# A change to a kernel

A Trainium2 kernel in raw Bass. Each change is traced through the code before it is run; then its result is given, and at the end why.

## The inputs

The reference program's inputs, by name, type and shape:

~~~text
L0_attn_x: float32 [4, 512, 256]
L0_attn_W_K: float32 [16, 128, 256]
L0_attn_W_Q: float32 [16, 128, 256]
L0_attn_W_V: float32 [16, 128, 256]
L0_attn_W_O: float32 [256, 2048]
L0_ffn_down_w: float32 [256, 128]
L0_ffn_down_b: float32 [128]
L0_ffn_up_w: float32 [128, 256]
L0_ffn_up_b: float32 [256]
L0_ffn_router_w: float32 [256, 8]
L0_ffn_router_b: float32 [8]
L0_ffn_shared_w1: float32 [128, 128]
L0_ffn_shared_b1: float32 [128]
L0_ffn_shared_w2: float32 [128, 128]
L0_ffn_shared_b2: float32 [128]
L0_ffn_core_w: float32 [256, 256]
L0_ffn_core_b: float32 [256]
L0_ffn_e0_w1: float32 [128, 128]
L0_ffn_e0_b1: float32 [128]
L0_ffn_e0_w2: float32 [128, 128]
L0_ffn_e0_b2: float32 [128]
L0_ffn_e1_w1: float32 [128, 256]
L0_ffn_e1_b1: float32 [256]
L0_ffn_e1_w2: float32 [256, 128]
L0_ffn_e1_b2: float32 [128]
L0_ffn_e2_w1: float32 [128, 384]
L0_ffn_e2_b1: float32 [384]
L0_ffn_e2_w2: float32 [384, 128]
L0_ffn_e2_b2: float32 [128]
L0_ffn_e3_w1: float32 [128, 512]
L0_ffn_e3_b1: float32 [512]
L0_ffn_e3_w2: float32 [512, 128]
L0_ffn_e3_b2: float32 [128]
L0_ffn_e4_w1: float32 [128, 128]
L0_ffn_e4_b1: float32 [128]
L0_ffn_e4_w2: float32 [128, 128]
L0_ffn_e4_b2: float32 [128]
L0_ffn_e5_w1: float32 [128, 256]
L0_ffn_e5_b1: float32 [256]
L0_ffn_e5_w2: float32 [256, 128]
L0_ffn_e5_b2: float32 [128]
L0_ffn_e6_w1: float32 [128, 384]
L0_ffn_e6_b1: float32 [384]
L0_ffn_e6_w2: float32 [384, 128]
L0_ffn_e6_b2: float32 [128]
L0_ffn_e7_w1: float32 [128, 512]
L0_ffn_e7_b1: float32 [512]
L0_ffn_e7_w2: float32 [512, 128]
L0_ffn_e7_b2: float32 [128]
L0_c: float32 [4, 256]
L0_wmod: float32 [256, 1536]
~~~

## The kernel

This version passes the check below. Parts that the changes do not touch are left out, as marked.

~~~python
from contextlib import ExitStack
import concourse.bass as bass
from concourse import mybir
F32 = mybir.dt.float32
F32R = mybir.dt.float32r
U32 = mybir.dt.uint32
ALU = mybir.AluOpType
ACT = mybir.ActivationFunctionType
AX = mybir.AxisListType
B, S, D, H, DH = 4, 512, 256, 16, 128
NU = B * H
NG = 4
HID = [128, 256, 384, 512, 128, 256, 384, 512]
NC = sum(HID) // 128
EXPERT = [e for e, h in enumerate(HID) for _ in range(h // 128)]
LAG = 3
EULER = 2.718281828459045
WARM = 56, 4, 24
INV = 1.0 / float(DH) ** 0.5
BIG = 3.0e38
F_W1, F_DOWN, F_CORE, F_SH1, F_SH2, F_UP, F_RT = 0, 2560, 2816, 3328, 3456, 3584, 3840
F_END = 3856
W2_END = NC * 128
C_ID, C_MASK, C_EXM, C_IOTA, C_COST, C_RB, C_ONE, C_END = 0, 128, 640, 800, 808, 816, 824, 832
B_DOWN, B_SH1, B_B1, B_SH2, B_END = 0, 1, 2, 22, 23
P_OFF = [0, 128, 384, 768]
S_AT = [(1, 0), (2, 256), (1, 128), (0, 0)]
S_ORDER = [(1, [0, 2]), (0, [3]), (2, [1])]
T_OFF = [0, 512, 1024, 896]
T_AT = [0, 0, 0, 384]
T_COLS = {0: (0, 512), 1: (512, 1024), 2: (1024, 1280)}
T_ORDER = [(2, [2]), (1, [1, 3]), (0, [0])]
def unit(u):
    return u // 16, (u % 16) // 4, u % 4
def attention_plan():
    pre, post = {}, {}
    fill = {}
    def put(where, i, *events):
        where.setdefault(i, []).extend(events)
    put(post, 0, ("mg",))
    put(post, 1, ("ms",))
    for b in (1, 2, 3):
        i = (0, 3, 6)[b - 1]
        fill[i] = [[("st", b, 0)], [("st", b, 1)], [("st", b, 2)], [("st", b, 3)]]
        fill[i + 1] = [[("nm", b, 0)], [("nm", b, 1)]]
        put(post, i + 1, ("h", b, 0))
        put(post, i + 1 + (b > 1), ("h", b, 1))
    for n in range(4, 16):
        put(pre, 16 * (n // 4 - 1) + 5 + 2 * (n % 4), ("wh", n))
    for n in range(16, 20):
        put(pre, 34 + n, ("wh", n))
    fill[20] = [[("d0", 0)], [("d0", 1)], [], [], [("d0", 2)]]
    for b in range(2):
        fill[54 + 4 * b] = [[("st", B + b, k)] for k in range(4)]
        fill[55 + 4 * b] = [[("nm", B + b, 0)], [("nm", B + b, 1)]]
        put(post, 55 + 4 * b, ("h2", b, 0))
        put(post, 56 + 4 * b, ("h2", b, 1))
        put(post, 57 + 4 * b, ("r", b))
    fill[58] = [[("rs", 0, 1), ("rs", 0, 2)]] + fill[58]
    put(post, 58, *[("rp", 0, c) for c in range(4)])
    fill[59] += [[], [("rs", 0, 3)], [("rs", 0, 4)]]
    fill[60] = [[("rs", 0, k)] for k in range(5, 10)]
    fill[61] = [[("rs", 0, k)] for k in range(10, 15)]
    put(post, 61, ("wt", 0))
    fill[62] = [[("st", 6, 0), ("st", 6, 1)], [("st", 6, 2)], [("st", 6, 3)], [("nm", 6, 0), ("nm", 6, 1)]]
    put(post, 63, ("wh", 20), ("h2", 2, 0), ("h2", 2, 1))
    plan = [("b1",), ("mod0",)] + [("st", 0, k) for k in range(4)] + [("silu",), ("wh", 0), ("wh", 1),
            ("nm", 0, 0), ("nm", 0, 1), ("mod",),
            ("h", 0, 0), ("h", 0, 1), ("q", 0), ("k", 0), ("wh", 2), ("S", 0), ("q", 1), ("k", 1), ("norm", 0), ("wh", 3),
            ("v", 0, 0), ("v", 0, 1), ("T", 0)]
    for i in range(NU):
        steps = list(fill.get(i, []))
        def add(*events):
            for ev in events:
                plan.append(ev)
                if steps and ev[0] in ("S", "q", "wo", "z", "v", "T"):
                    plan.extend(steps.pop(0))
        if i + 1 < NU:
            add(("S", i + 1))
        if i + 2 < NU:
            add(("q", i + 2), ("k", i + 2))
        if i + 1 < NU:
            add(("norm", i + 1))
        if i >= 2:
            add(("wo", i // 2 - 1, i % 2))
        add(*pre.get(i, []))
        add(("z", i))
        if i + 2 < NU:
            add(("v", i // 2 + 1, i % 2))
        if i + 1 < NU:
            add(("T", i + 1))
        plan += [ev for group in steps for ev in group]
        plan += post.get(i, [])
        if i + 2 == NU:
            plan.append(("dn", 0))
    return plan
def ffn_plan():
    last = NU // 2 - 1
    at = {}
    def put(t, j, *events):
        at.setdefault((t, j), []).extend(events)
    put(0, 0, ("rs", 1, 1), ("wh", 21))
    put(0, 1, ("rs", 1, 2), ("wo", last, 0))
    put(0, 2, ("wo", last, 1), ("wl", 0), ("wl", 1), ("wl", 2), ("wl", 3))
    put(0, 3, ("wh", 22))
    for c in range(3):
        put(0, 7 + c, ("dta", c))
    put(0, 10, ("dt",))
    for k, j in enumerate((5, 6, 7, 8)):
        put(0, j, ("st", 7, k))
    put(0, 10, ("nm", 7, 0))
    put(0, 11, ("nm", 7, 1))
    put(0, 12, ("h2", 3, 0))
    put(0, 13, ("h2", 3, 1), ("hs", 0, 0))
    put(0, 15, ("gx", 0, 0), ("hs", 0, 1))
    put(0, 17, ("gx", 0, 1))
    put(0, 18, ("dn", 1))
    put(1, 6, ("D", 0))
    for b, n in ((1, 7), (2, 28), (3, 49)):
        def at_(i, *events):
            put(*divmod(i, NC + 1), *events)
        if b > 1:
            at_(n, ("r", b))
            at_(n + 1, ("rs", b, 1), ("rs", b, 2))
        for c in range(4):
            at_(n + 2 + 2 * c, ("rp", b, c))
        for k in range(3, 15):
            at_(n + 10 + (k - 3) // 3, ("rs", b, k))
        at_(n + 14, ("wt", b))
    for t in range(1, B):
        put(t, 2, ("D", t), ("xb", t - 1))
        put(t, 6, ("o", t - 1), ("hs", t, 0))
        put(t, 8, ("gx", t, 0), ("hs", t, 1), ("up", t - 1, 0))
        put(t, 10, ("gx", t, 1), ("up", t - 1, 1))
        if t + 1 < B:
            put(t, 17, ("dn", t + 1))
    put(B - 1, 18, ("xb", B - 1))
    chunks = B * (NC + 1)
    plan, later = [], []
    for n in range(chunks + LAG):
        if n < chunks:
            plan.append(("w1", n))
        if n >= LAG:
            plan.append(("w2", n - LAG))
        plan += at.get(divmod(n, NC + 1), [])
        if n >= LAG and EXP_OF(n - LAG) != EXP_OF(n - LAG + 1):
            t, e = EXP_OF(n - LAG)
            plan.append(("acc", t, e))
            if e and 8 * t + e + 3 < 8 * B:
                later.append(8 * t + e + 3)
        while later and (later[0] < 8 or ("wt", later[0] // 8) in plan):
            plan.append(("wl", later.pop(0)))
    plan += [("o", B - 1), ("up", B - 1, 0), ("up", B - 1, 1)]
    return plan
def EXP_OF(n):
    t, j = divmod(n, NC + 1)
    return t, (0 if j == 0 else 1 + EXPERT[j - 1])
MISC = {"h": True, "q": True, "k": True, "v": True, "z": True, "wo": False, "h2": True, "r": False,
        "dn": True, "up": False, "wt": False, "D": False, "mg": False, "ms": False, "dt": False}
BY_V = (0, 21, 22)
OWN = [("acc", B - 1, 8)]
def build(nc, x, ct, wmod, wat, wfa, wfb, cst, bcol, b2, ub, cb, out, scr, scw):
    plan = attention_plan() + ffn_plan()
    use, rd = {}, {}
    for ev in plan:
        if ev[0] in MISC:
            use[ev] = len(use)
            if MISC[ev[0]]:
                rd[ev] = len(rd)
    accs = [ev for ev in plan if ev[0] in ("acc",)]
    acc_no = {ev[1:]: n for n, ev in enumerate(accs)}
    last_chunk = {}
    first_chunk = {}
    for n in range(B * (NC + 1)):
        last_chunk[EXP_OF(n)] = n
        first_chunk.setdefault(EXP_OF(n), n)
    wo_before = {}
    for ev in plan:
        if ev[0] in ("h", "h2"):
            wo_before[ev] = sum(1 for w in plan[:plan.index(ev)] if w[0] == "wo")
    with ExitStack() as ctx:
        def sb(name, cols, dt=F32, parts=128):
            return ctx.enter_context(nc.sbuf_tensor(name, [parts, cols], dt))
        def sem(name):
            return ctx.enter_context(nc.semaphore(name))
        hh, hl = sb("hh", 4096, F32R), sb("hl", 4096, F32R)
        W = [sb("W0", 8192, F32R), sb("W1", 8192, F32R)]
        X = sb("X", 4096)
        tmp = sb("tmp", 1024)
        fb = sb("fb", 1024)
        stage = sb("stage", 2048)
        cc = sb("cc", C_END)
        gab = sb("gab", 2048)
        bc = sb("bc", B_END)
        rows = sb("rows", 128 + 1024, parts=8)
        oub = sb("oub", 256)
        modt = sb("modt", 32)
        sil = sb("sil", 24)
        mv = sb("mv", 8 + 24)
        rs = sb("rs", 16)
        sm = sb("sm", 4)
        nb = sb("nb", 4)
        ri = sb("ri", 4)
        wg = sb("wg", 128)
        rt = sb("rt", 256)
        ebase = sb("ebase", 32)
        ru = sb("ru", 32, U32)
        g0 = sb("g0", 20 + 160 + 8)
        Dz = sb("Dz", 128, mybir.dt.bfloat16)
        Dm = sb("Dm", 128, parts=8)
        g0z = sb("g0z", 320, F32R)
        with ExitStack() as att:
            def sa(name, cols, dt=F32):
                return att.enter_context(nc.sbuf_tensor(name, [128, cols], dt))
# ... lines 215 to 218 left out
            PB = sa("PB", 1280)
# ... lines 220 to 227 left out
        PS = [ctx.enter_context(nc.psum_tensor(f"S{n}", [128, 512], F32)) for n in range(3)]
        PT = [ctx.enter_context(nc.psum_tensor(f"T{n}", [128, 512], F32)) for n in range(2)] + [PS[2]]
        M = [ctx.enter_context(nc.psum_tensor(f"M{n}", [128, 512], F32)) for n in range(3)]
# ... lines 231 to 254 left out
        s_fin, s_out = sem("s_fin"), sem("s_out")
        def bank(ev):
            return M[use[ev] % 3]
        def hT(b, k):
            s = slice(b * 1024 + k * 512, b * 1024 + k * 512 + 512)
            return hh[:, s], hl[:, s]
        def hTc(b, k, c):
            s = slice(b * 1024 + k * 512 + c * 128, b * 1024 + k * 512 + c * 128 + 128)
            return hh[:, s], hl[:, s]
        def wt(slot, at, n):
            return W[slot][:, at:at + n], W[slot][:, 4096 + at:4096 + at + n]
        def zs(h):
            return zt[:, h * 1024:h * 1024 + 512], zt[:, h * 1024 + 512:h * 1024 + 1024]
        def u_at(t):
            o = (t % 2) * 1024
            return ur[:, o:o + 512], ur[:, o + 512:o + 1024]
        def gx_at(t, k):
            o = (t % 2) * 1024 + k * 512
            return gxh[:, o:o + 512], gxl[:, o:o + 512]
        def u32(t):
            return stage[:, 512:1024] if t else u0[:]
        def acc_at(t):
            return stage[:, 1024 + (t % 2) * 512:1536 + (t % 2) * 512]
        def Gs(n):
            o = (n % 4) * 1024
            return Gr[:, o:o + 512], Gr[:, o + 512:o + 1024]
        def wb_at(i):
            o = (i % 2) * 512
            return (gab if i % 4 < 2 else tmp)[:, o:o + 512]
        def wT(t):
            return rows[0:8, 128 + (t % 2) * 512:640 + (t % 2) * 512]
        def xn_at(ev):
            return stage[:, 0:1024] if ev[:2] == ("h2", 3) else tmp[:]
        def lane(pair, a, n):
            return pair[0][:, a:a + n], pair[1][:, a:a + n]
        def piece(n):
            if n < 16:
                return wat[n // 4][:, (n % 4) * 1024:(n % 4) * 1024 + 1024], (n // 4) % 2, (n % 4) * 1024, 1024
            if n < 20:
                a = (n - 16) * 1024
                w = min(1024, F_END - a)
                return wfa[:, a:a + w], 0, a, w
            a = (n - 20) * 1024
            w = min(1024, W2_END - a)
            return wfb[:, a:a + w], 1, a, w
        def piece_after(n):
            if n < 8:
                return None
            if n < 20:
                return ("wo", 8 * (n // 4) - 9, 1)
            return ("v", NU // 2 - 1, 1)
        block = ctx.enter_context(nc.Block())
        @block.sync
        def _(sp):
            def load(n):
                src, _, _, w = piece(n)
                sp.dma_start(stage[:, (n % 2) * 1024:(n % 2) * 1024 + w], src).then_inc(s_st[n % 2], 16)
            def load_x(b):
                sp.dma_start(X[:, b * 1024:b * 1024 + 1024], x[:, b * 1024:b * 1024 + 1024]).then_inc(s_x[b], 16)
# ... lines 314 to 318 left out
            for ev in plan:
                if ev[0] == "ms":
                    sp.wait_ge(mf, use[ev] + 1)
                    load_x(2)
                    load_x(3)
                elif ev[0] == "wh":
                    n = ev[1]
                    if n == 2:
                        sp.dma_start(X[:, 2048:4096], wmod[:, 1024:3072]).then_inc(s_wm2, 16)
                        load_x(1)
                    if n + 2 < 23:
                        sp.wait_ge(s_wl, n) if n else sp.wait_ge(s_wd, 1)
                        load(n + 2)
                elif ev[0] == "wt":
                    t = ev[1]
                    sp.wait_ge(me, use[ev] + 1)
                    sp.dma_start(scw[8 * t:8 * t + 8, :], wT(t)).then_inc(s_ws[t], 16)
                elif ev[0] == "wl":
                    i = ev[1]
                    sp.wait_ge(s_ws[i // 8], 16)
                    if i < 2:
                        sp.wait_ge(me, use[("wo", NU // 2 - 1, 1)] + 1)
                    elif i < 4:
                        sp.wait_ge(mf, use[("h2", 2, 1)] + 1)
                    else:
                        sp.wait_ge(s_ac, acc_no[divmod(i - 4, 8)[0], (i - 4) % 8 + 1] + 1)
                    sp.dma_start(wb_at(i), scw[i:i + 1, :].broadcast_to([128, 512])).then_inc(s_wb[i % 4], 16)
                elif ev[0] == "up" and (ev[2] == 1 or ev[1] == B - 1):
                    _, t, c = ev
                    sp.wait_ge(s_fin, 2 * t + c + 1)
# ... lines 349 to 352 left out
        def _(pool):
            pool.memset(rs[:, 12:16], -0.5).then_inc(s_mh, 1)
            pool.memset(ebase[:], float(EULER)).then_inc(s_mh, 1)
            pool.dma_start(bc[:], bcol).then_inc(s_bc, 16)
# ... lines 357 to 360 left out
            for ev in plan:
                if ev[0] == "st" and ev[2] == 3:
                    if ln_no == 0:
                        pool.wait_ge(s_mh, 2)
                    pool.wait_ge(s_ve, ln_no + 1)
                    pool.tensor_tensor(rs[:, 4:8], rs[:, 0:4], rs[:, 12:16], ALU.pow).then_inc(s_r0, 1)
                    ln_no += 1
                if ev[0] == "mg":
# ... lines 369 to 385 left out
                    pool.dma_start(gab[:], flat.broadcast_to([128, 2048])).then_inc(s_g, 16)
                if ev[0] == "acc" and ev[2] > 0 and ev not in OWN:
                    _, t, e = ev
                    i = 8 * t + e - 1
                    pool.wait_ge(s_ac, acc_no[(t, e)] + 1)
                    pool.wait_ge(s_pa, i) if i else None
                    pool.tensor_tensor(acc_at(t), acc_at(t), prod[:, (i % 2) * 512:(i % 2) * 512 + 512],
                                       ALU.add).then_inc(s_pa, 1)
                if ev[0] == "rp" or (ev[0] == "rs" and ev[2] == 9):
                    pool.wait_ge(s_rt, 15 * ev[1] + (3 if ev[0] == "rp" else 10))
                    if ev[0] == "rp":
# ... lines 397 to 399 left out
                    pool.tensor_tensor(dst, ebase[:, 0:w], src, ALU.pow).then_inc(s_le, 1)
                if ev[0] == "wh" and ev[1] not in BY_V:
                    n = ev[1]
                    _, slot, a, w = piece(n)
                    hi, lo = wt(slot, a, w)
                    pool.wait_ge(s_wh, n + 1)
                    pool.tensor_tensor(lo, stage[:, (n % 2) * 1024:(n % 2) * 1024 + w], hi.bitcast(F32),
                                       ALU.subtract).then_inc(s_wl, 1)
                if ev[0] == "wo":
                    _, p, c2 = ev
                    a = unit(2 * p)[1] * 1024 + c2 * 512
# ... lines 411 to 413 left out
                    pool.tensor_tensor(X[:, a:a + 512], X[:, a:a + 512], fb[:, c2 * 512:c2 * 512 + 512],
                                       ALU.add).then_inc(s_y, 1)
                if ev[0] == "hs":
                    _, t, k = ev
                    pool.wait_ge(me, use[("h2", t, 1)] + 1)
                    pool.wait_ge(mf, use[("h2", 3, 1)] + 1)
                    a, l = hT(t, k)
                    pool.wait_ge(s_xg, 2 * t + k)
                    pool.tensor_tensor(stage[:, 0:512], a.bitcast(F32), l.bitcast(F32), ALU.add).then_inc(s_hs, 1)
                if ev[0] == "xb":
# ... lines 424 to 433 left out
                    pool.tensor_tensor(y, y, gg.broadcast_to([128, 4, 256]), ALU.add).then_inc(s_xb, 1)
                if ev[0] == "up" and ev[1] < B - 1:
                    _, t, c = ev
                    y = X[:, t * 1024 + c * 512:t * 1024 + c * 512 + 512]
# ... lines 438 to 441 left out
        def _(act):
# ... lines 443 to 445 left out
            def exps(u, ns):
                for n in ns:
                    bk, chunks = S_ORDER[n]
                    act.wait_ge(s_M, 3 * u + n + 1)
                    if u > 0 and n == 0:
                        act.wait_ge(s_N, u)
                    for i in chunks:
                        w = 128 * (i + 1)
                        a = S_AT[i][1]
                        ins = act.activation(PB[:, P_OFF[i]:P_OFF[i] + w], PS[bk][:, a:a + w], ACT.Exp,
                                             bias=nb[:, i:i + 1], scale=-1.0, accum_out=sm[:, i:i + 1])
                    ins.then_inc(s_E, 1)
            for ev in plan:
# ... lines 459 to 462 left out
                elif kind == "b1":
                    act.wait_ge(s_bc, 16)
                    act.activation(g0[:, 0:20], bc[:, B_B1:B_B1 + 20], ACT.Gelu).then_inc(s_g0, 1)
                elif kind == "wh":
                    n = ev[1]
                    _, slot, a, w = piece(n)
                    act.wait_ge(s_st[n % 2], 16 * (n // 2 + 1))
                    if piece_after(n):
                        act.wait_ge(mf, use[piece_after(n)] + 1)
                    act.copy(wt(slot, a, w)[0], stage[:, (n % 2) * 1024:(n % 2) * 1024 + w]).then_inc(s_wh, 1)
                elif kind in ("h", "h2"):
                    _, b, k = ev
                    o = 0 if kind == "h" else 16
# ... lines 476 to 484 left out
                    if ev[:2] != ("h", 0):
                        act.activation(fb[:, 512 * k:512 * k + 512], bank(ev)[:], ACT.Identity, bias=bias,
                                       scale=scale).then_inc(s_v, 1)
                    act.activation(hT(b, k)[0], bank(ev)[:], ACT.Identity, bias=bias, scale=scale).then_inc(mh, 1)
                elif kind == "norm":
                    u = ev[1]
# ... lines 491 to 493 left out
                elif kind in ("q", "k", "v", "z"):
# ... lines 495 to 502 left out
                    else:
                        dst = zs(ev[1] % 4)[0]
                    act.copy(dst, bank(ev)[:]).then_inc(mh, 1)
                    if kind == "q" and ev[1] >= 2:
                        exps(ev[1] - 1, [1, 2])
                elif kind == "S":
                    u = ev[1]
                    exps(u, [0] if 1 <= u < NU - 1 else [0, 1, 2])
                elif kind == "T":
                    u = ev[1]
                    for n, (bk, _) in enumerate(T_ORDER):
                        a, z = T_COLS[bk]
                        act.wait_ge(s_T, 3 * u + n + 1)
                        act.copy(pth[:, a:z], PT[bk][:, 0:z - a]).then_inc(s_ph, 1)
                elif kind == "dn":
                    t = ev[1]
                    act.wait_ge(mf, use[ev] + 1)
                    if t == 0:
                        act.wait_ge(s_T, 3 * NU)
                    else:
                        act.wait_ge(s_xl, 2 * t)
                    act.activation(u32(t), bank(ev)[:], ACT.Gelu,
                                   bias=bc[:, B_DOWN:B_DOWN + 1]).then_inc(s_v, 1)
                    act.activation(u_at(t)[0], bank(ev)[:], ACT.Gelu,
                                   bias=bc[:, B_DOWN:B_DOWN + 1]).then_inc(mh, 1)
                elif kind == "gx":
                    _, t, k = ev
                    if k:
                        act.wait_ge(s_xl, 2 * t + 1)
                    elif t:
                        act.wait_ge(me, use[("dn", t)] + 1)
                    if t >= 2:
                        act.wait_ge(mf, use[("up", t - 2, 1)] + 1)
# ... lines 536 to 548 left out
        def _(pe):
            def mm3(o, lhs, rhs, start, stop, **kw):
                pe.matmul(o, lhs[0], rhs[0], start=start, stop=False, **kw)
                pe.matmul(o, lhs[0], rhs[1], start=False, stop=False, **kw)
                return pe.matmul(o, lhs[1], rhs[0], start=False, stop=stop, **kw)
            pe.wait_ge(s_z, 1)
            def warm(n):
                for _ in range(n):
                    pe.matmul(PT[0][:, 0:128], Dz[:], Dz[:], start=True, stop=True)
            warm(WARM[0])
            ln_no = 0
            for ev in plan:
                kind = ev[0]
                if kind in MISC:
                    m = use[ev]
                    o = bank(ev)
                    if m >= 3:
                        pe.wait_ge(me, m - 2)
                if kind == "wh" and ev[1] == 2:
                    warm(WARM[2])
                elif kind == "mod":
# ... lines 570 to 585 left out
                elif kind == "ms":
# ... lines 587 to 590 left out
                    ins.then_inc(mf, 1)
                elif kind in ("h", "h2"):
                    _, b, k = ev
                    if k == 0:
# ... lines 595 to 602 left out
                elif kind in ("q", "k"):
# ... lines 604 to 609 left out
                    for k in range(2):
                        if k and h == 0:
                            pe.wait_ge(me, use[("h", b, 1)] + 1)
                        ins = mm3(o[:], wt(g % 2, a + 512 * k, 128), hT(b, k), k == 0, k == 1)
                    ins.then_inc(mf, 1)
                elif kind == "v":
# ... lines 616 to 618 left out
                    for c in range(2):
                        for k in range(2):
                            ins = mm3(o[:, 256 * c:256 * c + 256], hTc(b, k, 2 * c2 + c),
                                      wt(g % 2, 2048 + 512 * k + 128 * h, 256), k == 0, k == 1)
                    ins.then_inc(mf, 1)
                elif kind == "S":
# ... lines 625 to 629 left out
                    kk = (qk[:, 1024:1536], qk[:, 1536:2048])
                    for n, (bk, chunks) in enumerate(S_ORDER):
                        if u > 0:
                            pe.wait_ge(s_E, 3 * u - 3 + n + 1)
# ... lines 634 to 639 left out
                elif kind == "T":
                    u = ev[1]
                    pe.wait_ge(s_N, u + 1)
                    pe.wait_ge(s_P3, u + 1)
                    for n, (bk, chunks) in enumerate(T_ORDER):
                        if u > 0:
                            pe.wait_ge(s_pl, 3 * u - 3 + n + 1)
# ... lines 647 to 652 left out
                elif kind == "z":
# ... lines 654 to 663 left out
                    ins.then_inc(mf, 1)
                elif kind == "wo":
                    _, p, c2 = ev
                    g = unit(2 * p)[0]
                    pe.wait_ge(me, use[("z", 2 * p + 1)] + 1)
                    pe.wait_ge(s_wl, 4 * g + 3)
                    for c in range(2):
                        for n in range(2):
                            h = (2 * p + n) % 4
                            ins = mm3(o[:, 256 * c:256 * c + 256], lane(zs(h), 256 * c2 + 128 * c, 128),
                                      wt(g % 2, 3072 + 256 * h, 256), n == 0, n == 1)
                    ins.then_inc(mf, 1)
                elif kind == "r":
                    b = ev[1]
                    pe.wait_ge(s_wl, 19)
                    pe.wait_ge(me, use[("h2", b, 1)] + 1)
                    both = W[0][:].rearrange("p (a n) -> p a n", a=2)
                    for c in range(4):
# ... lines 682 to 686 left out
                    ins.then_inc(mf, 1)
                elif kind == "dn":
                    t = ev[1]
                    pe.wait_ge(s_wl, 19)
                    pe.wait_ge(me, use[("h2", t, 1)] + 1)
                    for k in range(2):
                        ins = mm3(o[:], wt(0, F_DOWN + 128 * k, 128), hT(t, k), k == 0, k == 1)
                    ins.then_inc(mf, 1)
                elif kind == "w1":
                    n = ev[1]
                    t, j = divmod(n, NC + 1)
                    if j == 0:
                        pe.wait_ge(me, use[("dn", t)] + 1)
                    if n >= 3:
                        pe.wait_ge(s_gh, n - 2)
                    else:
                        pe.wait_ge(s_E, 3 * NU)
                    a = F_SH1 if j == 0 else F_W1 + 128 * (j - 1)
                    mm3(PS[n % 3][:], wt(0, a, 128), u_at(t), True, True).then_inc(s_f1, 1)
                elif kind == "w2":
                    n = ev[1]
                    t, j = divmod(n, NC + 1)
                    X_ = acc_no[EXP_OF(n)]
                    first, last = first_chunk[EXP_OF(n)] == n, last_chunk[EXP_OF(n)] == n
                    pe.wait_ge(s_gl, n + 1)
                    if n == 0:
                        pe.wait_ge(s_pl, 3 * NU)
                    if t == 0 and j and (j - 1) % 8 == 0:
                        (pe.wait_ge(s_wl, 20) if j == 1 else pe.wait_ge(s_wd, 1 + (j - 1) // 8))
                    if first and X_ >= 2:
                        pe.wait_ge(s_ac, X_ - 1)
                    w = wt(0, F_SH2, 128) if j == 0 else wt(1, 128 * (j - 1), 128)
                    ins = mm3(PT[X_ % 2][:], w, Gs(n), first, last)
                    if last:
                        ins.then_inc(s_o, 1)
                elif kind == "dta":
                    o = bank(("dt",))
                    if ev[1] == 0:
                        pe.wait_ge(s_wd, 3)
                        pe.wait_ge(s_gz, 1)
                        pe.wait_ge(me, use[("dt",)] - 2)
                    for c in range(7 * ev[1], min(NC, 7 * ev[1] + 7)):
                        w = wt(1, 128 * c, 128)
                        g = g0z[:, 16 * c:16 * c + 16]
                        pe.matmul(o[:, 0:16], w[0], g, start=(c == 0), stop=False)
                        ins = pe.matmul(o[:, 0:16], w[1], g, start=False, stop=(c == NC - 1))
                    if ev[1] == 2:
                        ins.then_inc(s_dt, 1)
                elif kind == "dt":
                    pe.wait_ge(s_dc, 1)
                    pe.matmul(o[0:8, 128:256], g0[:, 180:188], ident, start=True, stop=False)
                    pe.matmul(o[0:8, 128:256], cc[0:8, C_ONE:C_ONE + 8], rows[0:8, 0:128],
                              start=False, stop=True).then_inc(mf, 1)
                elif kind == "wt":
                    t = ev[1]
                    pe.wait_ge(s_rt, 15 * t + 15)
# ... lines 743 to 746 left out
                elif kind == "D":
                    t = ev[1]
                    pe.wait_ge(me, use[("wt", t)] + 1)
                    pe.wait_ge(me, use[("dt",)] + 1)
                    pe.matmul(o[:], Dm[0:8, :], wT(t), start=True, stop=True).then_inc(mf, 1)
                elif kind == "up":
                    _, t, c2 = ev
                    pe.wait_ge(s_xl, 2 * t + 2)
                    for c in range(2):
                        cx = 2 * c2 + c
                        oo = o[:, 256 * c:256 * c + 256]
                        for k in range(2):
                            mm3(oo, lane(gx_at(t, k), 128 * cx, 128), wt(0, F_CORE + 256 * k, 256), k == 0, False)
                        pe.wait_ge(s_oc, t + 1 + (c2 if t == B - 1 else 0))
                        ins = mm3(oo, lane((oh, ol), 128 * cx, 128), wt(0, F_UP, 256), False, True)
                    ins.then_inc(mf, 1)
        @block.vector
        def _(v):
            chain = [0]
            s_l = ctx.enter_context(nc.semaphore("s_l"))
            def link(ins):
                chain[0] += 1
                ins.then_inc(s_l, 1)
                v.wait_ge(s_l, chain[0])
            def bcast(ap, shape):
                return ap.broadcast_to(shape)
            def per(ap):
                return bcast(ap.rearrange("p (a n) -> p a n", n=1), [128, 4, 8])
            def router(ev, b, k):
# ... lines 776 to 782 left out
                if k == 0:
                    v.wait_ge(mf, use[ev] + 1)
                    if b:
                        v.wait_ge(s_rt, 15 * b)
                    o = bank(ev)[:, 0:64].rearrange("p (a n) -> p a n", a=4)
                    link(v.tensor_tensor(L3, o[:, :, 0:8], bcast(rb, [128, 4, 8]), ALU.add))
                    v.tensor_tensor(L3, L3, o[:, :, 8:16], ALU.add).then_inc(me, 1)
# ... lines 790 to 827 left out
            def silu():
                v.wait_ge(s_ct, 16)
                v.wait_ge(s_sil, 1)
                link(v.tensor_scalar(sil[:, 16:24], sil[:, 8:16], 1.0, None, ALU.add))
                link(v.reciprocal(sil[:, 16:24], sil[:, 16:24]))
                v.tensor_tensor(sil[:, 16:24], sil[:, 16:24], sil[:, 0:8], ALU.mult).then_inc(s_sil, 1)
            tmp_read = [use[("h", b, 1)] + 1 for b in range(B)] + [use[("h2", b, 1)] + 1 for b in range(B)]
            fb_held = [0, 0]
            xv = 0
            for ev in plan:
# ... lines 838 to 848 left out
                elif kind == "mg":
                    v.wait_ge(mf, use[ev] + 1)
                    v.tensor_copy(rows[0:4, 640:1152], bank(ev)[0:4, :]).then_inc(me, 1)
                elif kind == "ms":
                    v.wait_ge(mf, use[ev] + 1)
                    v.tensor_copy(modt[:, 16:24], bank(ev)[:, 0:8])
                    v.tensor_scalar(modt[:, 24:32], bank(ev)[:, 8:16], 1.0, None, ALU.add).then_inc(me, 1)
                elif kind == "wh" and ev[1] in BY_V:
                    n = ev[1]
                    _, slot, a, w = piece(n)
                    hi, lo = wt(slot, a, w)
                    v.wait_ge(s_wh, n + 1)
                    v.tensor_tensor(lo, stage[:, (n % 2) * 1024:(n % 2) * 1024 + w], hi.bitcast(F32), ALU.subtract)\
                     .then_inc(s_wd, 1)
                elif kind == "silu":
                    silu()
                elif kind == "st":
                    _, n, k = ev
                    b = n % B
# ... lines 868 to 883 left out
                    else:
                        v.wait_ge(s_st_, 3 * n + 3)
                        v.tensor_scalar(rs[:, 0:4], mv[:, 1:8:2], 1e-5, None, ALU.add).then_inc(s_ve, 1)
                elif kind == "nm":
                    _, n, k = ev
                    b = n % B
# ... lines 890 to 895 left out
                    for c in (2 * k, 2 * k + 1):
                        ins = v.tensor_scalar(dst[:, 256 * c:256 * c + 256],
                                              X[:, b * 1024 + 256 * c:b * 1024 + 256 * c + 256],
                                              mv[:, 2 * c:2 * c + 1], rs[:, 4 + c:5 + c], ALU.subtract, ALU.mult)
                    ins.then_inc(s_xn, 1)
                elif kind in ("h", "h2"):
                    _, b, k = ev
                    hi, lo = hT(b, k)
                    v.wait_ge(mh, rd[ev] + 1)
                    fb_held[k] = use[ev] + 1
                    if kind == "h" and b == 0:
                        link(v.tensor_scalar(fb[:, 512 * k:512 * k + 512], bank(ev)[:], modt[:, 8 + 4 * k:9 + 4 * k],
                                             modt[:, 4 * k:4 * k + 1], ALU.mult, ALU.add))
                    else:
                        xv += 1
                        v.wait_ge(s_v, xv)
                    v.tensor_tensor(lo, fb[:, 512 * k:512 * k + 512], hi.bitcast(F32), ALU.subtract).then_inc(me, 1)
                elif kind in ("q", "k", "v", "z"):
                    v.wait_ge(mh, rd[ev] + 1)
                    if kind == "q":
                        hi, lo = qk[:, 0:512], qk[:, 512:1024]
                    elif kind == "k":
                        hi, lo = qk[:, 1024:1536], qk[:, 1536:2048]
                    elif kind == "v":
                        o = (ev[1] % 2) * 1024 + ev[2] * 512
                        s = slice(o, o + 512)
                        hi, lo = vh[:, s], vl[:, s]
                    else:
                        hi, lo = zs(ev[1] % 4)
                    v.tensor_tensor(lo, bank(ev)[:], hi.bitcast(F32), ALU.subtract).then_inc(me, 1)
                elif kind == "S":
                    u = ev[1]
                    if u > 0:
                        v.wait_ge(s_E, 3 * u)
                    else:
                        v.wait_ge(s_c, 16)
                    for n, (bk, chunks) in enumerate(S_ORDER):
                        v.wait_ge(s_S, 3 * u + n + 1)
                        for i in chunks:
                            a, w = S_AT[i][1], 128 * (i + 1)
                            ins = v.tensor_tensor_reduce(PS[bk][:, a:a + w], PS[bk][:, a:a + w],
                                                         mask[:, 512 - w:512], -INV, BIG, ALU.add, ALU.min,
                                                         nb[:, i:i + 1])
                        ins.then_inc(s_M, 1)
                elif kind == "norm":
                    u = ev[1]
                    v.wait_ge(s_E, 3 * u + 3)
                    if u:
                        v.wait_ge(s_P3, u)
                    v.reciprocal(ri[:], sm[:]).then_inc(s_ri, 1)
                    v.wait_ge(s_ri, u + 1)
                    for i in (1, 0, 2):
                        p = PB[:, P_OFF[i]:P_OFF[i] + 128 * (i + 1)]
                        ins = v.tensor_scalar(p, p, ri[:, i:i + 1], None, ALU.mult)
                    ins.then_inc(s_N, 1)
                elif kind == "T":
                    u = ev[1]
                    for n, (bk, _) in enumerate(T_ORDER):
                        a, z = T_COLS[bk]
                        v.wait_ge(s_ph, 3 * u + n + 1)
                        v.tensor_tensor(ptl[:, a:z], PT[bk][:, 0:z - a], pth[:, a:z].bitcast(F32),
                                        ALU.subtract).then_inc(s_pl, 1)
                elif kind == "wo":
                    _, p, c2 = ev
                    b = unit(2 * p)[1]
                    v.wait_ge(mf, use[ev] + 1)
                    if p:
                        v.wait_ge(s_y, 2 * p + c2 - 1)
                    if fb_held[c2]:
                        v.wait_ge(me, fb_held[c2])
                        fb_held[c2] = 0
                    if p == 0:
                        v.wait_ge(s_g, 16)
                    ga = gab[:, b * 256:b * 256 + 256].rearrange("p (a n) -> p a n", a=1)
                    v.tensor_tensor(fb[:, c2 * 512:c2 * 512 + 512].rearrange("p (a n) -> p a n", a=2),
                                    bank(ev)[:].rearrange("p (a n) -> p a n", a=2), bcast(ga, [128, 2, 256]),
                                    ALU.mult).then_inc(me, 1)
                elif kind in ("r", "rs"):
                    b, k = ev[1], (0 if kind == "r" else ev[2])
                    if k:
                        v.wait_ge(s_rt, 15 * b + k)
                    router(ev, b, k).then_inc(s_rt, 1)
                elif kind == "d0":
                    k = ev[1]
                    gz = g0[:, 20:180].rearrange("p (a n) -> p a n", n=8)
                    z3 = g0z[:].rearrange("p (a n) -> p a n", n=16)
                    if k == 0:
                        v.wait_ge(s_g0, 1)
                        a = g0[:, 0:20].rearrange("p (a n) -> p a n", n=1)
                        ex = cc[:, C_EXM:C_EXM + 160].rearrange("p (a n) -> p a n", n=8)
                        v.tensor_tensor(gz, ex, bcast(a, [128, 20, 8]), ALU.mult).then_inc(s_d0, 1)
                    elif k == 1:
                        v.wait_ge(s_d0, 1)
                        v.tensor_copy(z3[:, :, 0:8], gz).then_inc(s_d0, 1)
                    else:
                        v.wait_ge(s_d0, 2)
                        v.tensor_tensor(z3[:, :, 8:16], gz, z3[:, :, 0:8].bitcast(F32), ALU.subtract).then_inc(s_gz, 1)
                elif kind == "dt":
                    o = bank(ev)
                    v.wait_ge(s_dt, 1)
                    link(v.tensor_copy(g0[:, 180:188], o[:, 0:8]))
                    v.tensor_tensor(g0[:, 180:188], g0[:, 180:188], o[:, 8:16], ALU.add).then_inc(s_dc, 1)
                    v.wait_ge(mf, use[ev] + 1)
                    v.tensor_copy(Dm[0:8, :], o[0:8, 128:256]).then_inc(me, 1)
                elif kind == "wt":
                    v.wait_ge(mf, use[ev] + 1)
                    if ev[1] == 0:
                        v.wait_ge(s_gd, 32)
                    elif ev[1] >= 2:
                        v.wait_ge(s_ws[ev[1] - 2], 16)
                        v.wait_ge(mf, use[("D", ev[1] - 2)] + 1)
                    v.tensor_copy(wT(ev[1]), bank(ev)[0:8, :]).then_inc(me, 1)
                elif kind == "D":
                    t = ev[1]
                    if t == 0:
                        v.wait_ge(s_pa, 8)
                        v.wait_ge(mf, use[ev] + 1)
                        v.tensor_tensor(acc_at(t), acc_at(t), bank(ev)[:], ALU.add).then_inc(me, 1)
                    else:
                        v.wait_ge(mf, use[ev] + 1)
                        if t >= 2:
                            v.wait_ge(s_oc, t - 1)
                        v.tensor_scalar(acc_at(t), bank(ev)[:], bc[:, B_SH2:B_SH2 + 1], None, ALU.add).then_inc(me, 1)
                elif kind == "acc" and ev not in OWN:
                    _, t, e = ev
                    n = acc_no[(t, e)]
                    v.wait_ge(s_o, n + 1)
                    if e == 0:
                        if t == 0:
                            v.wait_ge(s_wd, 2)
                            v.tensor_scalar(acc_at(t), PT[n % 2][:], 0.1, bc[:, B_SH2:B_SH2 + 1], ALU.mult,
                                            ALU.add).then_inc(s_ac, 1)
                        else:
                            v.wait_ge(me, use[("D", t)] + 1)
                            v.scalar_tensor_tensor(out=acc_at(t), in0=PT[n % 2][:], scalar=0.1, in1=acc_at(t),
                                                   op0=ALU.mult, op1=ALU.add).then_inc(s_ac, 1)
                    else:
                        i = 8 * t + e - 1
                        v.wait_ge(s_wb[i % 4], 16 * (i // 4 + 1))
                        if i >= 2:
                            v.wait_ge(s_pa, i - 1)
                        v.tensor_tensor(prod[:, (i % 2) * 512:(i % 2) * 512 + 512], PT[n % 2][:], wb_at(i),
                                        ALU.mult).then_inc(s_ac, 1)
                elif kind == "o" and ev[1] == B - 1:
                    t, i = B - 1, 8 * B - 1
                    n = acc_no[OWN[0][1:]]
                    v.wait_ge(s_o, n + 1)
                    v.wait_ge(s_wb[i % 4], 16 * (i // 4 + 1))
                    v.wait_ge(s_pa, i)
                    v.wait_ge(mf, use[("up", t - 1, 1)] + 1)
                    for c in (0, 256):
                        q, y = prod[:, (i % 2) * 512 + c:(i % 2) * 512 + c + 256], acc_at(t)[:, c:c + 256]
                        link(v.tensor_tensor(q, PT[n % 2][:, c:c + 256], wb_at(i)[:, c:c + 256], ALU.mult))
                        link(v.tensor_tensor(y, y, q, ALU.add))
                        link(v.tensor_copy(oh[:, c:c + 256], y))
                        v.tensor_tensor(ol[:, c:c + 256], y, oh[:, c:c + 256].bitcast(F32), ALU.subtract)\
                         .then_inc(s_oc, 1)
                elif kind == "o":
                    t = ev[1]
                    if t == 0:
                        v.wait_ge(me, use[("D", t)] + 1)
                    else:
                        v.wait_ge(s_pa, 8 * t + 8)
                        v.wait_ge(mf, use[("up", t - 1, 1)] + 1)
                    link(v.tensor_copy(oh[:], acc_at(t)))
                    v.tensor_tensor(ol[:], acc_at(t), oh[:].bitcast(F32), ALU.subtract).then_inc(s_oc, 1)
                elif kind == "dn":
                    v.wait_ge(mh, rd[ev] + 1)
                    xv += 1
                    v.wait_ge(s_v, xv)
                    hi, lo = u_at(ev[1])
                    v.tensor_tensor(lo, u32(ev[1]), hi.bitcast(F32), ALU.subtract).then_inc(me, 1)
                elif kind == "gx":
                    _, t, k = ev
                    xv += 1
                    v.wait_ge(s_xg, 2 * t + k + 1)
                    v.wait_ge(s_v, xv)
                    hi, lo = gx_at(t, k)
                    v.tensor_tensor(lo, stage[:, 512:1024], hi.bitcast(F32), ALU.subtract).then_inc(s_xl, 1)
                elif kind == "w1":
                    n = ev[1]
                    xv += 1
                    v.wait_ge(s_gh, n + 1)
                    v.wait_ge(s_v, xv)
                    hi, lo = Gs(n)
                    v.tensor_tensor(lo, G32[:, (n % 2) * 512:(n % 2) * 512 + 512], hi.bitcast(F32),
                                    ALU.subtract).then_inc(s_gl, 1)
                elif kind == "up":
# ... lines 1084 to 1089 left out
                    g = gab[:, 1024 + t * 256:1280 + t * 256].rearrange("p (a n) -> p a n", a=1)
                    v.tensor_tensor(f, bank(ev)[:].rearrange("p (a n) -> p a n", a=2), bcast(g, [128, 2, 256]),
                                    ALU.mult).then_inc(me, 1)
                    if t == B - 1:
# ... lines 1094 to 1097 left out
def kernel(**inputs):
# ... lines 1099 to 1101 left out
    A = {k: np.asarray(v) for k, v in inputs.items()}
    f = "L0_ffn_"
    def rowsplit(w):
        k = w.shape[0] // 128
        return w.reshape(k, 128, -1).transpose(1, 0, 2).reshape(128, -1)
    def perhead(w):
        return w.reshape(4, 4, 128, 2, 128).transpose(0, 4, 3, 1, 2).reshape(4, 128, 1024)
    wo = A["L0_attn_W_O"].reshape(256, 4, 4, 128).transpose(1, 3, 2, 0).reshape(4, 128, 1024)
    wat = np.concatenate([perhead(A["L0_attn_W_Q"]), perhead(A["L0_attn_W_K"]), perhead(A["L0_attn_W_V"]), wo], 2)
    wfa = np.concatenate([A[f"{f}e{e}_w1"] for e in range(8)] +
                         [rowsplit(A[f + "down_w"]), rowsplit(A[f + "core_w"]), A[f + "shared_w1"],
# ... lines 1113 to 1120 left out
    cst[:, C_MASK + 384:C_MASK + 512] = np.where(np.tril(np.ones((128, 128))) > 0, 0, -1e10)
    for c, e in enumerate(EXPERT):
        cst[:, C_EXM + 8 * c:C_EXM + 8 * c + 8] = np.arange(8) != e
    cst[:, C_IOTA:C_IOTA + 8] = np.arange(8)
# ... lines 1125 to 1138 left out
    for name, a in ins.items():
        arrays["in_" + name] = np.ascontiguousarray(a)
        aps[name] = nc.dram_tensor("in_" + name, a.shape, F32, kind="ExternalInput").ap()
    out = nc.dram_tensor("out_0", (128, 4096), F32, kind="ExternalOutput").ap()
    scr = nc.dram_tensor("scr", (2, 4, 256), F32, kind="Internal").ap()
    scw = nc.dram_tensor("scw", (8 * B, 512), F32, kind="Internal").ap()
# ... lines 1145 to 1149 left out
~~~

## The check

Each version is built for the chip and then run in the instruction-level simulator with its race detector on. The run must end, and the outputs must be finite and agree with the reference within bounds. A version can fail by a data race, a semaphore race, a deadlock, NaN or inf, wrong values, a read of memory that it has not written, or a refusal by the build. The simulator fills memory that was never written with NaN and refuses most reads of bytes that still belong to an earlier tile. The race detector takes semaphore waits and drains, with what follows from them, as order. Queue order serves between TensorE's matmuls and transposes, except in the row-tile case below; on another engine it does not order a compute instruction's write after an earlier compute instruction's read, whatever the distance. It also counts as data races, when nothing orders them, two engines on one PSUM bank and 32-partition quadrant, reads included; two matmuls from different row tiles of one tiling mode into one bank and quadrant; and two Pool instructions in which different Q7 cores both read or both write the same 16 partitions, the cores being counted from each operand's start partition. A wait on an engine's compute instruction covers its earlier compute instructions. Most reads of SBUF or PSUM bytes last written under another tensor's name are refused, padding included.

## Change 1, to the kernel above

~~~diff
--- before.py
+++ after.py
@@ -63,7 +63,8 @@
     fill[61] = [[("rs", 0, k)] for k in range(10, 15)]
     put(post, 61, ("wt", 0))
     fill[62] = [[("st", 6, 0), ("st", 6, 1)], [("st", 6, 2)], [("st", 6, 3)], [("nm", 6, 0), ("nm", 6, 1)]]
-    put(post, 63, ("wh", 20), ("h2", 2, 0), ("h2", 2, 1))
+    put(post, 61, ("wh", 20))
+    put(post, 62, ("wh", 21))
     plan = [("b1",), ("mod0",)] + [("st", 0, k) for k in range(4)] + [("silu",), ("wh", 0), ("wh", 1),
             ("nm", 0, 0), ("nm", 0, 1), ("mod",),
             ("h", 0, 0), ("h", 0, 1), ("q", 0), ("k", 0), ("wh", 2), ("S", 0), ("q", 1), ("k", 1), ("norm", 0), ("wh", 3),
@@ -99,24 +100,25 @@
     at = {}
     def put(t, j, *events):
         at.setdefault((t, j), []).extend(events)
-    put(0, 0, ("rs", 1, 1), ("wh", 21))
+    put(0, 0, ("rs", 1, 1))
     put(0, 1, ("rs", 1, 2), ("wo", last, 0))
-    put(0, 2, ("wo", last, 1), ("wl", 0), ("wl", 1), ("wl", 2), ("wl", 3))
+    put(0, 2, ("wo", last, 1), ("wl", 0), ("wl", 1))
     put(0, 3, ("wh", 22))
+    put(0, 4, ("h2", 2, 0))
+    put(0, 5, ("h2", 2, 1), ("wl", 2), ("wl", 3))
+    for k, j in enumerate((6, 7, 8, 9)):
+        put(0, j, ("st", 7, k))
     for c in range(3):
-        put(0, 7 + c, ("dta", c))
-    put(0, 10, ("dt",))
-    for k, j in enumerate((5, 6, 7, 8)):
-        put(0, j, ("st", 7, k))
-    put(0, 10, ("nm", 7, 0))
-    put(0, 11, ("nm", 7, 1))
-    put(0, 12, ("h2", 3, 0))
-    put(0, 13, ("h2", 3, 1), ("hs", 0, 0))
-    put(0, 15, ("gx", 0, 0), ("hs", 0, 1))
-    put(0, 17, ("gx", 0, 1))
-    put(0, 18, ("dn", 1))
+        put(0, 9 + c, ("dta", c))
+    put(0, 12, ("dt",), ("nm", 7, 0))
+    put(0, 13, ("nm", 7, 1))
+    put(0, 14, ("h2", 3, 0))
+    put(0, 15, ("h2", 3, 1), ("hs", 0, 0))
+    put(0, 17, ("gx", 0, 0), ("hs", 0, 1))
+    put(0, 20, ("dn", 1))
+    put(0, 19, ("gx", 0, 1))
     put(1, 6, ("D", 0))
-    for b, n in ((1, 7), (2, 28), (3, 49)):
+    for b, n in ((1, 6), (2, 27), (3, 48)):
         def at_(i, *events):
             put(*divmod(i, NC + 1), *events)
         if b > 1:
@@ -124,9 +126,11 @@
             at_(n + 1, ("rs", b, 1), ("rs", b, 2))
         for c in range(4):
             at_(n + 2 + 2 * c, ("rp", b, c))
-        for k in range(3, 15):
+        for k in range(3, 10):
             at_(n + 10 + (k - 3) // 3, ("rs", b, k))
-        at_(n + 14, ("wt", b))
+        for k in range(10, 15):
+            at_(n + 14 + (k - 10) // 3, ("rs", b, k))
+        at_(n + 16, ("wt", b))
     for t in range(1, B):
         put(t, 2, ("D", t), ("xb", t - 1))
         put(t, 6, ("o", t - 1), ("hs", t, 0))
@@ -990,11 +994,13 @@
                     else:
                         v.wait_ge(s_d0, 2)
                         v.tensor_tensor(z3[:, :, 8:16], gz, z3[:, :, 0:8].bitcast(F32), ALU.subtract).then_inc(s_gz, 1)
-                elif kind == "dt":
-                    o = bank(ev)
+                elif kind == "dta" and ev[1] == 2:
+                    o = bank(("dt",))
                     v.wait_ge(s_dt, 1)
                     link(v.tensor_copy(g0[:, 180:188], o[:, 0:8]))
                     v.tensor_tensor(g0[:, 180:188], g0[:, 180:188], o[:, 8:16], ALU.add).then_inc(s_dc, 1)
+                elif kind == "dt":
+                    o = bank(ev)
                     v.wait_ge(mf, use[ev] + 1)
                     v.tensor_copy(Dm[0:8, :], o[0:8, 128:256]).then_inc(me, 1)
                 elif kind == "wt":
~~~

### Trace

1. Diff, in order.
 - Attention plan: `wh 20` moves to post 61 and `wh 21` to post 62; `h2 2,*` leaves post 63. Touches stage, W1, tmp, fb, hh/hl.
 - FFN plan, iteration 0: `wl 2,3` go to (0,5), `h2 2` to (0,4)/(0,5), `st 7` to 6..9, `dta` to 9..11, `dt` and `nm 7,0` to 12, `h2 3` to 14/15, `hs`/`gx` to 15, 17 and 19, `dn 1` to 20.
 - Router starts become 6, 27, 48; `rs 10..14` move to n+14 and n+15, `wt` to n+16.
 - Vector: the read of the `dta` result moves from `dt` to `dta 2` (s_dt, s_dc, g0[180:188]).

2. Does `wh 20` overwrite weights still needed? Piece 20 goes to W1[0:1024] (Q of group 3), 21 to [1024:2048] (K), 22 to [2048:2560] (V). `piece_after` gives `("v", 31, 1)`, which sits in the body of i=61 (i//2+1=31, i%2=1). q/k of unit 63 are issued earlier in that body. Post 61 follows it, so ACT's `act.wait_ge(mf, use[piece_after(n)] + 1)` names an earlier event and covers every q/k/v matmul. `wo` reads from column 3072, which these pieces never reach.

3. Staging for these pieces. Load 20 is issued at `wh 18` (pre 52) and load 21 at `wh 19`, both before post 61. Load 22 is issued at `wh 20` after s_wl >= 20: Pool pieces 1..20 are done, and Pool had waited for ACT's copy. Piece 22 fills stage[0:512]. s_wd still runs 1, 2, 3 for pieces 0, 21, 22, since Vector takes them in that order. `acc_at(0)`, stage[1024:1536], is first written at acc(0,0) in iteration 3 behind `v.wait_ge(s_wd, 2)`.

4. `nm 7` writes stage[0:1024] at iterations 12 and 13, while Vector read piece 22 there at iteration 3, and queue order alone does not settle that write. Before `nm 7,0`, Vector at `dta 2` (iteration 11) waits s_dt; PE's `dta 0` had waited s_wd >= 3, the increment of that very read. ACT's read is behind s_wh 23. Ordered.

5. Bank of `dt`. The MISC order is now wo(31,0), wo(31,1), h2(2,0), h2(2,1), dt, h2(3,0), h2(3,1), dn 1. The previous user of dt's bank is wo(31,1), read by Vector. PE's `pe.wait_ge(me, use[("dt",)] - 2)` is that event's index plus 1. Between `dta 0` (iteration 9) and `dt` (12) no MISC event occurs; `rp`, `rs`, `st` are not MISC. Nobody else writes the bank.

6. Could the earlier read of `dta` hang? Vector at iteration 11 has already handled w1 11. PE needs s_gh 9 for w1 11, s_gl 9 for w2 8, then s_wd 3 and s_gz 1, all produced earlier. It raises s_dt; Vector copies under `link`, adds, raises s_dc. PE's `dt` waits s_dc before writing o[0:8,128:256], so no bank overlap with Vector's two reads. The final copy waits mf and raises me exactly once, at `dt`, so the me count stays in use order.

7. fb with `h2 2` behind the last `wo`. wo(31,0) waits s_y >= 61, the Pool read of wo(30,0); fb_held from h2(1,*) was already waited for by the next wo. `wo_before` for h2(2,*) becomes 64 instead of 62. Its use is in left-out ACT lines; any wait on it names wo(31,1) at iteration 2, ahead of iteration 4, so it is reachable. ACT's next fb write, for h2(3,0), waits for PE, whose bank wait is me >= use(h2(2,0))+1, Vector's read of that half. h2(3,1) pairs with h2(2,1) the same way.

8. tmp. `nm 6` writes it in fill 62, PE reads it at iterations 4 and 5. `wl 2,3` wait `mf` for h2(2,1), then overwrite it. A suspicion: acc(0,1) comes at iteration 4 (chunk 1 + LAG 3), so `later` emits `wl 4` before `wl 2,3`. `wl 4` waits s_ac >= 2, and acc(0,1) needs only s_wb[0]=16 from `wl 0`. acc(0,2) is iteration 6 with `wl 1`; acc(0,3), iteration 9, needs `wl 2`, issued at 5. Slots go to separate semaphores s_wb[i % 4]: `wl 4` makes s_wb[0]=32 only after its 16 was consumed. No cycle arises.

9. Does removing `h2 2` from post 63 remove an ordering for the first FFN writes? PE `w1 0` waits me of dn 0 and s_E 192; `w2 0` waits s_pl 192. PE had also run z 63, which consumes Vector's ptl. wo(31) still reads zt at iterations 1 and 2 as before, and Vector waits mf for it before prod is written at iteration 4. The alias layout is left out, but these shown orders remain.

10. Router. b=1: rp at 8, 10, 12, 14; rs 3..9 at 16..18; rs 10..12 at 20, rs 13,14 at 21, wt at 22=(1,1). D 1 is (1,2), after it. b=2: r at 27=(1,6), wt 43=(2,1), D at (2,2). b=3: r 48=(2,6), wt 64=(3,1), D (3,2). s_rt stays 15 per batch; Pool's rs 9 waits 15b+10, the increment of rs 9. `wl 8..10` now come at iteration 22; acc(1,1), needing wl 8, is iteration 25. `wl 16` follows wt 2 at 43, and acc(2,1) is 46.

11. r 2 shares (1,6) with D 0. D 0 precedes it in the list and waits s_pa 8, raised for acc(0,8) at iteration 23. r 2's bank was wt 1's, read at 22. wT reuse by wt 2 and 3 waits s_ws and D 0 or D 1, both earlier in the plan.

12. hs/gx/dn. hs(0,0) follows h2(3,1) inside (0,15), and waits its mf before writing stage[0:512]. gx(0,0) 17, hs(0,1) 17 after it (s_xg 1), gx(0,1) 19, dn 1 at 20. ACT's dn 1 waits s_xl 2, so stage[512:1024] is free. w1 21 needs me of dn 1, which Vector reaches in iteration 20. dn 1's bank was dt's, freed at 12. s_v increments follow plan order on both engines, so `xv` still matches.

13. Weighing. No fault appears. The riskiest new access is Vector's read of the dt bank at `dta 2`, closed by `v.wait_ge(s_dt, 1)` and by PE's wait on s_dc. The reordered `wl 4` ahead of `wl 2,3` closes through s_ac 2. What remains uncertain is the left-out h2, router and alias lines. The forecast is that this version should pass.

Verdict before the run: it passes the check (chance of passing: 82 in 100).

### Result

The version passed the check.

## Why change 1 passed

A near version deadlocked:

~~~text
DeadlockException: Deadlock detected!
simulate(): machine quiescent with 8 timeline(s) still parked — deadlock:
  Core 0: DVE waits for ACT, ACT waits for DVE.
  Core 0: DVE is stuck at I-12375 (EventSemaphore, just before kernel.py:1073): mh (Sem122) is 273 and must be >= 274. ACT I-2460 (Activation, kernel.py:530) would add 1, but comes 1 instruction after I-2459, where ACT is stuck; 2 more instructions would add to it.
  Core 0: ACT is stuck at I-2459 (Activation, kernel.py:528): s_xl (Sem146) is 1 and must be >= 2. DVE I-12391 (TensorTensor, kernel.py:1080) would add 1, but comes 10 instructions after I-12375, where DVE is stuck; 6 more instructions would add to it.
[cut]
~~~

From that version to this one:

~~~diff
--- before.py
+++ after.py
@@ -116,6 +116,6 @@
     put(0, 15, ("h2", 3, 1), ("hs", 0, 0))
     put(0, 17, ("gx", 0, 0), ("hs", 0, 1))
-    put(0, 18, ("dn", 1))
-    put(0, 20, ("gx", 0, 1))
+    put(0, 20, ("dn", 1))
+    put(0, 19, ("gx", 0, 1))
     put(1, 6, ("D", 0))
     for b, n in ((1, 6), (2, 27), (3, 48)):
~~~

The fragile place is the order of `("gx", 0, 1)` and `("dn", 1)`. Both go through `stage[:, 512:1024]`: it is `u32(1)` for `dn 1`, and Vector's `gx` reads it. ACT therefore runs `act.wait_ge(s_xl, 2 * t)`, at t=1 s_xl >= 2, before `dn 1` writes there. Vector's `gx(0,0)` supplies the first increment and its `gx(0,1)` the second. Each engine walks `plan` in order, so `gx(0,1)` must come before `dn 1`. This version has `put(0, 19, ("gx", 0, 1))` and `put(0, 20, ("dn", 1))`. The reversed source lines do not matter, because `at` is keyed by iteration.

The near version had `dn 1` at 18 and `gx(0,1)` at 20. In its run ACT stopped at I-2459 with s_xl at 1, needing 2. Vector stopped in `dn 1` with mh at 273, needing 274. ACT I-2460, one instruction after ACT's stop, would have raised mh. Vector's I-12391, 10 instructions after its own stop, would have raised s_xl. The two differing lines remove that cycle.

The deciding rule comes from the code's waits and plan order, with the Trainium skill's PSUM page stating that the ScalarE and VectorE queues are strict FIFO. `w1 21` still finds its input, since `dn 1` at iteration 20 precedes it.

On a chip. No chip run of this version is shown, and a pass in the simulator leaves that open.

The trace in hindsight. The forecast was right. Step 12 decided it: it placed `gx(0,1)` at 19 and `dn 1` at 20 and tied them through s_xl 2, though it did not say that the opposite order would hang. Step 13 named the `dt` bank as the riskiest access; that place also closes, through s_dt and s_dc. Recounted and holding: s_y 61, `wo_before` 64, `wl 4` at iteration 4 ahead of `wl 2,3` at 5, and `wt` at 22, 43 and 64. Step 4 rested on the unprinted destination of `nm`, step 7 on ACT's unprinted h2 waits, and step 9 on the unprinted `z` body and aliases. The pass settles those doubts for the checker.

To carry over. When events move in a shared plan that several in-order engines walk, check each counted wait in a moved event: the engine that supplies its last increment must be able to reach that increment without waiting, directly or through other engines, for anything behind this wait. Here `dn 1` needs both `gx(0,*)` events first.
